# A change to a kernel

A Trainium2 kernel in raw Bass. Each change is traced through the code before it is run; then its result is given, and at the end why.

## The inputs

From the reference program:

~~~python
kernel_name = 'mk_conv_seq_d4_conv_nhwc256_ffa9a0'
~~~

The reference program's inputs, by name, type and shape:

~~~text
x: float32 [2, 64, 64, 256]
L0_conv_Wq: float32 [256, 256]
L0_conv_Wk: float32 [256, 256]
L0_conv_Wv1: float32 [256, 256]
L0_conv_Wv2: float32 [256, 256]
L0_conv_Wo: float32 [256, 256]
L0_conv_ln_agg_g: float32 [256]
L0_conv_ln_agg_b: float32 [256]
L0_conv_W1: float32 [256, 512]
L0_conv_b1: float32 [512]
L0_conv_W2: float32 [512, 256]
L0_conv_b2: float32 [256]
L0_conv_ln_out_g: float32 [256]
L0_conv_ln_out_b: float32 [256]
L1_conv_ln_gamma: float32 [256]
L1_conv_ln_beta: float32 [256]
L1_conv_w_q: float32 [256, 256]
L1_conv_b_q: float32 [256]
L1_conv_w_k: float32 [256, 256]
L1_conv_b_k: float32 [256]
L1_conv_w_v: float32 [256, 256]
L1_conv_b_v: float32 [256]
L1_conv_w_p: float32 [256, 256]
L1_conv_b_p: float32 [256]
L2_conv_Wq: float32 [256, 256]
L2_conv_Wk: float32 [256, 256]
L2_conv_Wv1: float32 [256, 256]
L2_conv_Wv2: float32 [256, 256]
L2_conv_Wo: float32 [256, 256]
L2_conv_ln_agg_g: float32 [256]
L2_conv_ln_agg_b: float32 [256]
L2_conv_W1: float32 [256, 512]
L2_conv_b1: float32 [512]
L2_conv_W2: float32 [512, 256]
L2_conv_b2: float32 [256]
L2_conv_ln_out_g: float32 [256]
L2_conv_ln_out_b: float32 [256]
L3_conv_kernel: float32 [3, 3, 256]
~~~

## The kernel

This version passes the check below. Parts that the changes do not touch are left out, as marked.

~~~python
from contextlib import ExitStack
import numpy as np
import concourse.bass as bass
from concourse import mybir
F32 = mybir.dt.float32
F32R = mybir.dt.float32r
ALU = mybir.AluOpType
ACT = mybir.ActivationFunctionType
AX_X = mybir.AxisListType.X
AX_XY = mybir.AxisListType.XY
P = 128
B, N, E, H = 2, 64, 256, 8
D = E // H
KC = E // P
F = 2 * E
FC = F // P
R = P // D
BANK = 512
PAIRS = N // 2
GROUPS = N // 4
HD = 5
HPOOL = H - HD
CU = 16
REGIONS = E // 64
EPS_TRI = 1e-5
EPS_GLOBAL = 1e-3
TOK = N * N
KT = TOK // P
CHUNK = TOK // BANK
class Step:
    def __init__(self, half, odd, per=2):
        self.half, self.odd, self.per = half, odd, per
    def __add__(self, k):
        return Step(self.half, self.odd + k, self.per)
    def __sub__(self, k):
        return self + -k
    @property
    def slot(self):
        return self.odd % 2
    @property
    def pair(self):
        return self.half + self.odd // 2
    @property
    def number(self):
        return self.half * self.per + self.odd
CREDIT = 96
def after(step, per=1, nth=None):
    return step.number * per + (per if nth is None else nth) + CREDIT
def slot_after(step, dmas=1):
    return (step.pair + 1) * (16 * dmas) + CREDIT
def quarter(sems, n):
    return list(sems)[n::4]
def credit_share(eng, sems, n):
    for sem in quarter(sems, n):
        eng.sem_inc(sem, CREDIT)
# ... lines 56 to 88 left out
def inverse_root(eng, lib, variance, root, to, tmp, sem, step):
    lib.reciprocal(to, root).then_inc(sem, 1)
    eng.wait_ge(sem, after(step, 5, 1))
    lib.tensor_tensor(tmp, to, to, ALU.mult).then_inc(sem, 1)
# ... lines 93 to 97 left out
    lib.tensor_tensor(to, to, tmp, ALU.mult).then_inc(sem, 1)
    eng.wait_ge(sem, after(step, 5))
def high_part(lib, to, of):
    return lib.tensor_copy(to, of)
def triangle_layer(nc, consts, x, w, out, name):
    with ExitStack() as ctx:
        def sb(what, shape):
            return ctx.enter_context(nc.sbuf_tensor(f"{name}_{what}", shape, F32))
        def sem(what):
            return ctx.enter_context(nc.semaphore(f"{name}_{what}"))
        psum = ctx.enter_context(nc.psum_tensor(f"{name}_psum", [P, 8, BANK], F32))
        eye = consts["eye"][:, :]
        wv1, wo = sb("wv1", [P, KC, E]), sb("wo", [P, REGIONS, E])
        w1, w2 = sb("w1", [P, KC, F]), sb("w2", [P, FC, E])
        agg_g, agg_b, b1 = sb("agg_g", [P, KC]), sb("agg_b", [P, KC]), sb("b1", [P, FC])
        out_g, out_b, b2 = sb("out_g", [P, E]), sb("out_b", [P, E]), sb("b2", [P, KC])
        row_mask = sb("row_mask", [P, 2])
        v2 = sb("v2", [P, E, N])
        scores = sb("scores", [P, R * N, N])
# ... lines 117 to 145 stand in the diff
        stats1, stats2 = small[:, 48:54], small[:, 54:60]
        root, near, rstd, shift = (small[:, 60 + 2 * k:62 + 2 * k] for k in range(4))
        eps = small[:, 70:71]
        x_toks = x.rearrange("b (s i) j c -> b s (i j) c", i=2)
        x_cols = x.rearrange("b r (s j) c -> b s j r c", j=2)
# ... lines 151 to 158 stand in the diff
                 "probs_ready", "a_mm", "a_copy", "d_ready", "p_ready", "unit_mm",
                 "o_copy", "wo_mm", "h0_ready", "stats1", "mean1", "stats2",
                 "mean2", "root", "rstd", "hn_ready", "hT_mm", "hT_copy", "w1_mm",
                 "relu_ready", "w2_mm", "on_ready", "scaled", "out_ready", "out_stored",
                 "settled", "sp_settled")
        s = {k: sem(k) for k in names}
        with nc.Block() as block:
            @block.gpsimd
            def _(pool):
                credit_share(pool, s.values(), 0)
            @block.scalar
            def _(act):
                credit_share(act, s.values(), 1)
            @block.sync
            def _(sp):
                credit_share(sp, s.values(), 2)
            @block.vector
            def _(dve):
                credit_share(dve, s.values(), 3)
                for i in range(2):
                    ins = nc.vector.tensor_reduce(row_mask[:, i:i + 1],
                                                  eye.rearrange("p (g i q) -> p i g q", g=4, i=2)[:, i], AX_XY, ALU.add)
                ins.then_inc(mask_made, 1)
# ... lines 182 to 197 stand in the diff
                s_psum = psum[:, 4:8, 0:E]
                @block.sync
                def _(sp):
                    def load(g, i):
                        sp.wait_ge(s["xT_mm"], after(g - 2))
                        for t in range(2):
                            sp.dma_start(x_row[g.slot][:, t, :],
                                         x_toks[bass.ds(b, 1), bass.ds(i * 2 + t, 1)].rearrange("a s p c -> p (a s c)")
                                         ).then_inc(rows_in[g.slot], 16)
                            for j in range(2):
                                sp.dma_start(x_col[g.slot][N * j:N * j + N, t, :],
                                             x_cols[bass.ds(b, 1), bass.ds(i * 2 + t, 1), j].rearrange("a s r c -> r (a s c)")
                                             ).then_inc(cols_in[g.slot], 16)
                    def load_weights(sp):
                        for dst, src in ((wv1, w["Wv1"]), (w1, w["W1"]), (w2, w["W2"])):
                            sp.dma_start(dst[:, :, :], src.rearrange("(k p) n -> p k n", p=P)).then_inc(weights_in, 16)
                        wo_rows = w["Wo"].rearrange("(k q g) n -> g q k n", k=REGIONS, g=4)
                        for g in range(4):
                            for i in range(2):
                                rows = slice(32 * g + 16 * i, 32 * g + 16 * i + 16)
                                sp.dma_start(wo[rows, :, :], wo_rows[g]).then_inc(weights_in, 16)
                        for dst, src in ((agg_g, w["ln_agg_g"]), (agg_b, w["ln_agg_b"]), (b1, w["b1"]), (b2, w["b2"])):
                            sp.dma_start(dst[:, :], src.rearrange("(k p) -> p k", p=P), allow_slow_non_contiguous=True).then_inc(weights_in, 16)
                        for dst, src in ((out_g, w["ln_out_g"]), (out_b, w["ln_out_b"])):
                            sp.dma_start(dst[:, :], src.rearrange("(a n) -> a n", a=1).to_broadcast([P, E])).then_inc(weights_in, 16)
# ... lines 223 to 229 stand in the diff
                        for u in range(2):
                            load(Step(half + i, 2 + u), i * 2 + 2 + u)
                    sp.wait_ge(weights_in, (b + 1) * (16 * WEIGHTS))
# ... lines 233 to 350 stand in the diff
            ND, NPL = len(ORDINAL["D"]), len(ORDINAL["P"])
            LOW = P
            LAST_LOW = ORDINAL["D"][LOW // CU - 1]
            A, OW, T, V, Y, X, Z = (0, 1), 2, 3, 4, 5, 6, 7
            HALF = PAIRS // 2
            moments = psum[:, X, E:E + 4]
            mean_of, var_of = (moments.rearrange("p (a b) -> p b a", b=2)[:, k] for k in range(2))
            tmp1, tmp2 = (psum[:, X, E + 4 + 2 * k:E + 6 + 2 * k] for k in range(2))
            h0 = psum[:, Y, 0:E]
            def first_channel(u):
                e = UNITS[u]
                return (0 if e == "D" else HD * D) + ORDINAL[e].index(u) * CU
# ... lines 363 to 374 left out
            def single_steps(eng, body):
                first = b * PAIRS
                def straight(n):
                    body(Step(first, n, 1), n + 1 < PAIRS, 0 <= n < PAIRS, 0 <= n - 1 < PAIRS,
# ... lines 379 to 381 left out
                with eng.Fori(2, PAIRS - 2) as n:
                    body(Step(first + n, 0, 1), True, True, True, True, n)
                for n in range(PAIRS - 2, PAIRS + 2):
                    straight(n)
            def after_root(n, nth=5, per=5):
                return (n.number + b - 1) * per + nth + CREDIT
# ... lines 388 to 394 left out
            with nc.Block() as block:
                @block.sync
                def _(sp):
                    def load_pair(m, i):
                        sp.wait_ge(s["pairT_mm"], after(m - 1))
                        sp.dma_start(x_pair, x_toks[bass.ds(b, 1), bass.ds(i, 1)].rearrange("a s p c -> p (a s c)")
                                     ).then_inc(s["pair_in"], 16)
                    def load_res(m, i):
                        sp.wait_ge(s["h0_ready"], after(m - 1))
                        sp.dma_start(x_res, x_toks[bass.ds(b, 1), bass.ds(i, 1)].rearrange("a s p c -> p (a s c)")
                                     ).then_inc(s["res_in"], 16)
                    def store(m, i):
                        sp.wait_ge(s["out_ready"], after(m))
                        sp.dma_start(out_toks[bass.ds(b, 1), bass.ds(i, 1)].rearrange("a s p c -> p (a s c)"),
                                     on).then_inc(s["out_stored"], 16)
# ... lines 410 to 427 left out
                def _(pe):
                    def unit(n, u):
                        if UNITS[u] == "D":
                            k = ORDINAL["D"].index(u)
                            pe.wait_ge(s["d_ready"], after(n, ND, k + 1))
                            src = prod_d[k % 2]
                        else:
                            k = ORDINAL["P"].index(u)
                            pe.wait_ge(s["p_ready"], after(n, NPL, k + 1))
                            src = prod_p[k % 2]
# ... lines 438 to 442 left out
                        for at_ in range(CU):
                            c = first_channel(u) + at_
                            region, g = c // N, c % 4
                            mm = nc.tensor.matmul(psum[32 * g:32 * g + 32, OW, region * N:region * N + N],
                                                  v1_diag[:, c * 32:c * 32 + 32], src[:, at_ * N:at_ * N + N],
                                                  start=(u == 0 and at_ < 4), stop=(u == NU - 1 and at_ >= CU - 4),
                                                  skip_group_check=True)
                        mm.then_inc(s["unit_mm"], 1)
                    def body(n, prep, units, dense, last, i):
                        nxt, prv, old = n + 1, n - 1, n - 2
# ... lines 453 to 455 left out
                        if dense:
                            pe.wait_ge(s["o_copy"], after(prv))
                            pe.wait_ge(s["hT_copy"], after(prv - 1))
                            for k in range(REGIONS):
# ... lines 460 to 501 left out
                        if dense:
                            pe.wait_ge(s["hn_ready"], after(prv))
# ... lines 504 to 509 left out
                        if dense:
                            pe.wait_ge(s["hT_copy"], after(prv))
                            pe.wait_ge(s["relu_ready"], after(prv - 1))
# ... lines 513 to 524 left out
                def _(act):
                    def body(n, prep, units, dense, last, i):
                        nxt, prv, old = n + 1, n - 1, n - 2
                        if last:
                            act.wait_ge(s["w1_mm"], after(old))
                            act.wait_ge(s["w2_mm"], after(old - 1))
                            for f in range(FC):
                                ins = nc.scalar.activation(reluT[:, f * P:f * P + P], psum[:, Z, f * P:f * P + P],
                                                           ACT.Relu, bias=b1[:, f:f + 1])
                            ins.then_inc(s["relu_ready"], 1)
                        if prep:
                            act.wait_ge(s["a_copy"], after(nxt - 1))
                            for c in range(2 * R):
                                r, ii = divmod(c, 2)
                                ins = nc.scalar.activation(
# ... lines 540 to 543 left out
                            ins.then_inc(s["exp_ready"], 1)
                        if dense or last:
                            if dense:
                                act.wait_ge(s["mean1"], after(prv))
# ... lines 548 to 550 left out
                        if prep:
                            act.wait_ge(s["pairT_mm"], after(nxt))
                            act.wait_ge(s["v1_mm"], after(nxt - 1))
                            nc.scalar.activation(x_pairT, psum[:, V, 0:E], ACT.Copy).then_inc(s["pairT_copy"], 1)
                        if dense:
                            act.wait_ge(s["rstd"], after_root(n, 5))
                            act.wait_ge(s["hT_mm"], after(prv - 1))
# ... lines 558 to 571 left out
                        if dense:
                            act.wait_ge(s["hT_mm"], after(prv))
                            act.wait_ge(s["w2_mm"], after(prv - 1))
                            for k in range(KC):
                                ins = nc.scalar.activation(hT[:, k * P:k * P + P], psum[:, Y, k * P:k * P + P], ACT.Identity,
                                                           bias=agg_b[:, k:k + 1], scale=agg_g[:, k:k + 1])
                            ins.then_inc(s["hT_copy"], 1)
                        if prep:
                            act.wait_ge(s["v1_mm"], after(nxt))
                            act.wait_ge(s["v1_diag_zero"], b + 1 + CREDIT)
                            act.wait_ge(s["unit_mm"], after(nxt - 1, NU, LAST_LOW + 1))
                            put_v1(0).then_inc(s["v1_low"], 1)
                        if units:
                            act.wait_ge(s["unit_mm"], after(n, NU))
                            act.wait_ge(s["wo_mm"], after(n - 1))
                            for ii in range(2):
                                ins = nc.scalar.activation(o_sb[:, :, ii, :],
                                                           psum[:, OW, 0:E].rearrange("p (k j) -> p k j", k=REGIONS),
                                                           ACT.Copy, scale=row_mask[:, ii:ii + 1])
                            ins.then_inc(s["o_copy"], 1)
# ... lines 592 to 594 left out
                    def put_v1(upper):
                        for ii in range(2):
                            rows = slice(N * ii, N * ii + N)
                            first = v1_diag[rows, LOW * 32 * upper + 16 * ii:]
                            to = bass.AP(first.tensor, first.offset,
                                         [list(first.ap[0]), [64 * 32, 2], [4 * 32 + 1, 16], [32, 4]])
                            ins = nc.scalar.activation(to, psum[rows, V, E + LOW * upper:E + LOW * upper + LOW].rearrange(
# ... lines 602 to 605 left out
                def _(dve):
# ... lines 607 to 614 left out
                    def body(n, prep, units, dense, last, i):
                        nxt, prv, old = n + 1, n - 1, n - 2
                        if isinstance(i, int) and i == -1:
                            nc.vector.memset(psum[:, X, E:E + 8], 1.0).then_inc(s["small_set"], 1)
                            nc.vector.memset(eps, EPS_TRI).then_inc(s["small_set"], 1)
                            dve.wait_ge(s["small_set"], b * 2 + 2 + CREDIT)
# ... lines 621 to 623 left out
                        if dense:
                            dve.wait_ge(s["wo_mm"], after(prv))
                            dve.wait_ge(s["res_in"], slot_after_each(prv))
                            dve.wait_ge(s["hT_mm"], after(prv - 1))
                            nc.vector.tensor_tensor(h0, h0, x_res, ALU.add).then_inc(s["h0_ready"], 1)
# ... lines 629 to 640 left out
                        if dense:
                            dve.wait_ge(s["h0_ready"], after(prv))
# ... lines 643 to 646 left out
                        if dense:
                            dve.wait_ge(s["stats1"], after(prv))
# ... lines 649 to 657 left out
                        if dense or last:
# ... lines 659 to 665 left out
                            dve.wait_ge(s["hn_ready"], after(prv - 1))
# ... lines 667 to 674 left out
                    nc.vector.tensor_tensor(b1[:, :], b1[:, :], psum[:, Z, 0:FC], ALU.subtract).then_inc(b1_made, 1)
# ... lines 676 to 680 left out
                def _(pool):
# ... lines 682 to 690 left out
                    def body(n, prep, units, dense, last, i):
                        old = n - 2
                        if isinstance(i, int) and i == -1:
                            nc.gpsimd.memset(v1_diag, 0.0).then_inc(s["v1_diag_zero"], 1)
                        if units:
                            for u in range(0, 6):
                                unit(n, u)
                        if last:
                            pool.wait_ge(s["on_ready"], after(old))
                            nc.gpsimd.tensor_tensor(on, on, out_g[:, :], ALU.mult).then_inc(s["scaled"], 1)
                            pool.wait_ge(s["scaled"], after(old))
                            nc.gpsimd.tensor_tensor(on, on, out_b[:, :], ALU.add
                                                    ).then_inc(s["out_ready"], 1)
                    pair_steps(pool, body)
        clear(nc, [weights_in, mask_made, b1_mm, b1_made, b_made, *s.values()])
def global_layer(nc, consts, x, w, xn_dram, q_dram, out):
# ... lines 707 to 710 left out
    with ExitStack() as ctx:
        def sb(what, shape, dtype=F32):
            return ctx.enter_context(nc.sbuf_tensor(f"global_{what}", shape, dtype))
        def sem(what):
            return ctx.enter_context(nc.semaphore(f"global_{what}"))
        psum = ctx.enter_context(nc.psum_tensor("global_psum", [P, 8, BANK], F32))
        eye = consts["eye"][:, :]
        wq, wk, wv, wp = (sb(k, [P, KC, E]) for k in ("wq", "wk", "wv", "wp"))
# ... lines 719 to 726 left out
        work = sb("work", [P, 10816])
        at = [0]
        def part(n):
            at[0] += n
            return work[:, at[0] - n:at[0]]
# ... lines 732 to 739 left out
        at[0] = 0
        rows = [part(TOK) for _ in range(2)]
        qT = [part(KC * P).rearrange("p (k n) -> p k n", k=KC) for _ in range(2)]
# ... lines 743 to 764 left out
        with nc.Block() as block:
            @block.sync
            def _(sp):
                n = 0
                for dst, src in ((wq, w["w_q"]), (wk, w["w_k"]), (wv, w["w_v"]), (wp, w["w_p"])):
                    sp.dma_start(dst[:, :, :], src.rearrange("(k p) n -> p k n", p=P)).then_inc(weights_in, 16)
                    n += 1
                for dst, src in ((bq, w["b_q"]), (bk, w["b_k"]), (bv, w["b_v"])):
                    sp.dma_start(dst[:, :], src.rearrange("(k p) -> p k", p=P), allow_slow_non_contiguous=True).then_inc(weights_in, 16)
                    n += 1
                for dst, src in ((gamma, w["ln_gamma"]), (beta, w["ln_beta"]), (bp, w["b_p"])):
                    sp.dma_start(dst[:, :], src.rearrange("(a n) -> a n", a=1).to_broadcast([P, E])).then_inc(weights_in, 16)
# ... lines 777 to 805 left out
            def _(dve):
# ... lines 807 to 811 left out
                nc.vector.tensor_copy(wv[:, :, :], psum[:, 1, :].rearrange("p (k n) -> p k n", k=KC)).then_inc(fold_copy, 1)
# ... lines 813 to 817 left out
        with nc.Fori(0, B) as b:
# ... lines 819 to 827 left out
            with nc.Block() as block:
                @block.sync
                def _(sp):
# ... lines 831 to 834 left out
                    def store(g, i):
# ... lines 836 to 838 left out
                        sp.wait_ge(s["q_copy"], after(g, KC))
# ... lines 840 to 857 left out
                def _(dve):
                    def norm(g):
                        dve.wait_ge(x_loaded[g.slot], slot_after(g))
                        dve.wait_ge(s["centred"], after(g - 1, T4))
                        for t in range(T4):
                            ins = nc.vector.bn_stats(stats[:, 6 * t:6 * t + 6], x_in[g.slot][:, t, :])
                        ins.then_inc(s["stats"], 1)
                        dve.wait_ge(s["stats"], after(g))
                        settle(dve, s["settled"])
                        for t in range(T4):
                            ins = nc.vector.bn_aggr(mv[:, 2 * t:2 * t + 2], stats[:, 6 * t:6 * t + 6])
                        ins.then_inc(s["mean"], 1)
# ... lines 870 to 875 left out
                        for t in range(T4):
                            nc.vector.tensor_scalar(centred[:, t, :], x_in[g.slot][:, t, :], mv[:, 2 * t:2 * t + 1],
                                                    rstd[:, t:t + 1], ALU.subtract, ALU.mult).then_inc(s["centred"], 1)
                    def body(g, i, norms, ahead, now):
                        if norms:
                            norm(g + 2)
                        if now:
                            keys, tiles = bass.ds(i * BANK, BANK), bass.ds(i * T4, T4)
                            dve.wait_ge(s["k_sum"], after(g, KC))
                            high_part(nc.vector, k_high[:, :, keys], k_sum).then_inc(s["k_high"], 1)
                            dve.wait_ge(s["v_mm"], after(g))
                            v_psum = psum[:, 6:8, :].rearrange("p a (t c) -> p (a t) c", c=E)
                            high_part(nc.vector, v_high[:, tiles, :], v_psum).then_inc(s["v_high"], 1)
                            dve.wait_ge(s["v_high"], after(g))
                            nc.vector.tensor_tensor(v_low[:, tiles, :], v_psum, v_high[:, tiles, :].bitcast(F32), ALU.subtract
                                                    ).then_inc(s["v_low"], 1)
# ... lines 892 to 894 left out
                    def body(g, i, low):
                        pool.wait_ge(s["centred"], after(g, T4))
                        pool.wait_ge(xn_stored[(g - 2).slot], slot_after(g - 2))
                        pool.wait_ge(s["xT_mm"], after(g - 2))
                        nc.gpsimd.tensor_tensor(xn[g.slot], centred, gamma[:, :].unsqueeze(1).to_broadcast([P, T4, E]),
                                                ALU.mult).then_inc(s["scaled"], 1)
                        pool.wait_ge(s["scaled"], after(g))
                        nc.gpsimd.tensor_tensor(xn[g.slot], xn[g.slot], beta[:, :].unsqueeze(1).to_broadcast([P, T4, E]),
                                                ALU.add).then_inc(s["xn_ready"], 1)
                        if low:
                            split(g - 2, i - 2)
# ... lines 906 to 919 left out
                def _(pe):
                    def project(to, wt, g):
                        for m in range(KC):
                            for k in range(KC):
                                mm = nc.tensor.matmul(psum[:, to + m, :], wt[:, k, m * P:m * P + P], xnT[g.slot][:, k, :],
                                                      start=(k == 0), stop=(k == KC - 1))
                        return mm
# ... lines 927 to 951 left out
                    def body(g, i, norms, ahead, now):
                        if now:
                            act.wait_ge(s["q_mm"], after(g))
                            act.wait_ge(q_stored[(g - 2).slot], slot_after(g - 2, KC))
                            for k in range(KC):
                                nc.scalar.activation(qT_out[g.slot][:, k, :], psum[:, 2 + k, :], ACT.Identity,
                                                     bias=bq[:, k:k + 1]).then_inc(s["q_copy"], 1)
                        if norms:
                            act.wait_ge(s["variance"], after(g + 2))
                            nc.scalar.activation(root, variance, ACT.Sqrt).then_inc(s["root"], 1)
                        if now:
                            act.wait_ge(s["k_mm"], after(g))
                            act.wait_ge(s["k_low"], after(g - 1))
                            for k in range(KC):
                                nc.scalar.activation(k_sum[:, k, :], psum[:, 4 + k, :], ACT.Identity,
                                                     bias=bk[:, k:k + 1]).then_inc(s["k_sum"], 1)
                        if ahead:
                            act.wait_ge(s["xT_mm"], after(g + 1))
                            act.wait_ge(s["v_mm"], after(g - 1))
                            for k in range(KC):
                                nc.scalar.activation(xnT[(g + 1).slot][:, k, :], psum[:, k, :], ACT.Copy).then_inc(s["xT_copy"], 1)
# ... lines 973 to 987 left out
            with nc.Block() as block:
# ... lines 989 to 1022 left out
                def _(pe):
                    def body(n, scores, probs, dense, i):
                        nxt, prv = n + 1, n - 1
# ... lines 1026 to 1066 left out
                def _(act):
                    def body(n, scores, probs, dense, i):
                        nxt, prv = n + 1, n - 1
                        for c in range(CHUNK):
                            if scores:
                                act.wait_ge(s["scores_mm"], after(nxt, CHUNK, c + 1))
                                if c == 0:
                                    act.wait_ge(s["pT_mm"], after(nxt - 2, CHUNK))
                                nc.scalar.activation(rows[nxt.slot][:, c * BANK:(c + 1) * BANK], psum[:, SB[c % 2], :],
                                                     ACT.Copy).then_inc(s["scores_copy"], 1)
                        if scores:
                            act.wait_ge(s["neg_max"], after(nxt))
                            for e in range(EXPS):
                                part_ = rows[nxt.slot][:, e * (TOK // EXPS):(e + 1) * (TOK // EXPS)]
                                nc.scalar.activation(part_, part_, ACT.Exp, bias=neg_max[nxt.slot], scale=scale,
                                                     accum_out=sums[nxt.slot][:, e:e + 1]).then_inc(s["exp_ready"], 1)
                    tile_steps(act, body)
                @block.vector
                def _(dve):
# ... lines 1086 to 1092 left out
                    def body(n, scores, probs, dense, i):
                        nxt, prv = n + 1, n - 1
# ... lines 1095 to 1108 left out
                        for at_, op in enumerate(ORDER):
                            what, c = op[0], int(op[1:])
# ... lines 1111 to 1148 left out
def conv_layer(nc, consts, x, taps, out):
    G = N // 8
    NP = N + 2
    with ExitStack() as ctx:
        def sb(what, shape):
            return ctx.enter_context(nc.sbuf_tensor(f"conv_{what}", shape, F32))
        def sem(what):
            return ctx.enter_context(nc.semaphore(f"conv_{what}"))
        psum = ctx.enter_context(nc.psum_tensor("conv_psum", [P, 8, BANK], F32))
# ... lines 1158 to 1188 left out
        with nc.Fori(0, B) as b:
# ... lines 1190 to 1198 left out
            with nc.Block() as block:
# ... lines 1200 to 1221 left out
                def _(pe):
                    def body(g, i, ahead, now):
# ... lines 1224 to 1232 left out
                        if now:
# ... lines 1234 to 1236 left out
                            for t in range(4):
                                for k in range(KC):
                                    to = psum[:, 4 + 2 * g.slot + t // 2, (t % 2) * E + k * P:(t % 2) * E + k * P + P]
# ... lines 1240 to 1248 left out
                    def body(g, i, ahead, now):
                        if now:
                            act.wait_ge(s["image_copy"], rows_in(g, i))
                            act.wait_ge(s["back_mm"], after(g - 2))
                            for q, (dy, dx) in enumerate(PROD):
                                for k in range(KC):
                                    nc.scalar.activation(prod[g.slot][:, q, k, :].rearrange("p (r c) -> p r c", c=N),
                                                         img[:, k, bass.ds(i * 8 + dy, 8), dx:dx + N], ACT.Copy,
                                                         scale=tap[:, k, dy * 3 + dx:dy * 3 + dx + 1]).then_inc(s["products"], 1)
                        if ahead:
                            nxt = g + 2
                            act.wait_ge(s["xT_mm"], after(nxt))
                            for k in range(KC):
                                nc.scalar.activation(img[:, k, bass.ds((i + 2) * 8 + 1, 8), 1:N + 1],
                                                     psum[:, 2 * nxt.slot + k, :].rearrange("p (r c) -> p r c", c=N), ACT.Copy
                                                     ).then_inc(s["image_copy"], 1)
                        if now and (not isinstance(i, int) or i > 0):
                            send(g - 1)
# ... lines 1267 to 1275 left out
                def _(dve):
                    def body(g, i, ahead, now):
                        if now:
                            dve.wait_ge(s["image_copy"], rows_in(g, i))
                            dve.wait_ge(s["back_mm"], after(g - 2))
                            for a, (dy, dx) in enumerate(SUMS):
                                for k in range(KC):
                                    to = acc[g.slot][:, k, :].rearrange("p (r c) -> p r c", c=N)
                                    plus = img[:, k, bass.ds(i * 8 + 1, 8), 1:N + 1] if a == 0 else to
                                    if a:
                                        dve.wait_ge(s["summed"], after(g, NS, (a - 1) * KC + k + 1))
                                    nc.vector.scalar_tensor_tensor(
                                        out=to, in0=img[:, k, bass.ds(i * 8 + dy, 8), dx:dx + N],
                                        scalar=tap[:, k, dy * 3 + dx:dy * 3 + dx + 1], in1=plus,
                                        op0=ALU.mult, op1=ALU.add).then_inc(s["summed"], 1)
# ... lines 1291 to 1293 left out
    q_dram = nc.dram_tensor("qT", (B, KC, P, TOK), F32).ap()
# ... lines 1295 to 1325 left out
~~~

## The check

Each version is built for the chip and then run in the instruction-level simulator with its race detector on. The run must end, and the outputs must be finite and agree with the reference within bounds. A version can fail by a data race, a semaphore race, a deadlock, NaN or inf, wrong values, a read of memory that it has not written, or a refusal by the build. The simulator fills memory that was never written with NaN and refuses most reads of bytes that still belong to an earlier tile. The race detector takes semaphore waits and drains, with what follows from them, as order. Queue order serves between TensorE's matmuls and transposes, except in the row-tile case below; on another engine it does not order a compute instruction's write after an earlier compute instruction's read, whatever the distance. It also counts as data races, when nothing orders them, two engines on one PSUM bank and 32-partition quadrant, reads included; two matmuls from different row tiles of one tiling mode into one bank and quadrant; and two Pool instructions in which different Q7 cores both read or both write the same 16 partitions, the cores being counted from each operand's start partition. A wait on an engine's compute instruction covers its earlier compute instructions. Most reads of SBUF or PSUM bytes last written under another tensor's name are refused, padding included.

## Change 1, to the kernel above

~~~diff
--- before.py
+++ after.py
@@ -117,29 +117,6 @@
         scores_i = scores[:, :, :].rearrange("p (r i) l -> p r i l", r=R)
         neg_max = sb("neg_max", [P, R * N])[:, :]
         neg_max_i = neg_max.rearrange("p (r i) -> p r i", r=R)
-        work = sb("work", [P, 15744])
-        at = [0]
-        def part(n):
-            at[0] += n
-            assert at[0] <= 15744
-            return work[:, at[0] - n:at[0]]
-        x_row = [part(2 * E).rearrange("p (t c) -> p t c", t=2) for _ in range(2)]
-        x_col = [part(2 * E).rearrange("p (t c) -> p t c", t=2) for _ in range(2)]
-        rowT = part(KC * 2 * P).rearrange("p (k n) -> p k n", k=KC)
-        colT = [part(KC * 4 * N).rearrange("p (k n) -> p k n", k=KC) for _ in range(2)]
-        kT = [part(2 * 2 * P).rearrange("p (t n) -> p t n", t=2) for _ in range(2)]
-        qT = [part(2 * 2 * P).rearrange("p (t n) -> p t n", t=2) for _ in range(2)]
-        wq, wk, wv2 = (part(KC * E).rearrange("p (k n) -> p k n", k=KC) for _ in range(3))
-        group_max = part(R * N)
-        at[0] = 0
-        v1_diag = part(E * 32)
-        prod_d = [part(CU * N) for _ in range(2)]
-        prod_p = [part(CU * N) for _ in range(2)]
-        a_sb = [part(HPOOL * N) for _ in range(2)]
-        probs = part(2 * R * N)
-        x_pair, x_res, x_pairT, hn, hT, on = (part(E) for _ in range(6))
-        o_sb = part(REGIONS * P).rearrange("p (k i j) -> p k i j", k=REGIONS, i=2)
-        reluT = part(F)
         small = sb("small", [P, 80])
         sums = [small[:, 16 + 8 * k:24 + 8 * k] for k in range(2)]
         inv = small[:, 40:48]
@@ -151,8 +128,8 @@
         out_toks = out.rearrange("b (s i) j c -> b s (i j) c", i=2)
         weights_in, mask_made, b1_mm, b1_made, b_made = (sem(k) for k in ("weights_in", "mask_made", "b1_mm", "b1_made", "b_made"))
         WEIGHTS = 17
-        names = ("qkv_in", "rows_in0", "rows_in1", "cols_in0", "cols_in1", "xT_mm", "rowT_copy",
-                 "colT_copy", "v2_mm", "v2_copy", "qk_mm", "kT_copy", "q_copy",
+        names = ("qkv_in", "rows_in0", "rows_in1", "cols_in0", "cols_in1", "w_high", "w_low", "xT_mm", "row_high",
+                 "row_low", "col_high", "col_low", "v2_mm", "v2_copy", "q_mm", "k_mm", "kT_copy", "q_copy",
                  "scores_mm", "scores_copy", "group_max", "maxima",
                  "pair_in", "res_in", "v1_diag_zero", "small_set", "pairT_mm",
                  "pairT_copy", "v1_mm", "v1_low", "v1_high", "exp_ready", "inv_ready",
@@ -182,16 +159,30 @@
                 dve.wait_ge(mask_made, 1)
         rows_in, cols_in = (s["rows_in0"], s["rows_in1"]), (s["cols_in0"], s["cols_in1"])
         with nc.Fori(0, B) as b:
+            first = ExitStack()
+            def tile(what, shape, dtype=F32):
+                return first.enter_context(nc.sbuf_tensor(f"{name}_{what}", shape, dtype))
+            x_row = [tile(f"x_row{k}", [P, 2, E]) for k in range(2)]
+            x_col = [tile(f"x_col{k}", [P, 2, E]) for k in range(2)]
+            kT = [tile(f"kT{k}", [P, 2, 2 * P]) for k in range(2)]
+            qT = [tile(f"qT{k}", [P, 2, 2 * P])[:, :, :] for k in range(2)]
+            wq, wk, wv2 = (tile(what, [P, KC, E]) for what in ("wq", "wk", "wv2"))
+            wq_high, wk_high, wv2_high, wq_low, wk_low, wv2_low = (
+                tile(f"{what}_{part}", [P, KC, E], F32R) for part in ("high", "low") for what in ("wq", "wk", "wv2"))
+            row_high, row_low, col_high, col_low = (
+                [tile(f"{what}{k}", [P, KC, E], F32R)[:, :, :] for k in range(2)] for what in ("row_high", "row_low", "col_high", "col_low"))
+            group_max = tile("group_max", [P, R * N])[:, :]
             def group_steps(eng, body):
                 half = b * (GROUPS // 2)
-                body(Step(half, -1), None)
-                for g in range(2):
-                    body(Step(half, g), (0, g))
+                body(Step(half, -1), 0, True, False, False, False)
+                body(Step(half, 0), 0, True, True, False, False)
+                body(Step(half, 1), 1, True, True, True, False)
                 with eng.Fori(0, GROUPS // 2 - 2) as i:
                     for u in range(2):
-                        body(Step(half + i, 2 + u), (i, 2 + u))
-                for g in (GROUPS - 2, GROUPS - 1):
-                    body(Step(half, g), (0, g))
+                        body(Step(half + i, 2 + u), i * 2 + 2 + u, True, True, True, True)
+                body(Step(half, GROUPS - 2), GROUPS - 2, True, True, True, True)
+                body(Step(half, GROUPS - 1), GROUPS - 1, False, True, True, True)
+                body(Step(half, GROUPS), GROUPS, False, False, True, True)
             with nc.Block() as block:
                 t_bank, qk_bank = (0, 1), (2, 3)
                 v2_psum = psum[:, 4, :].rearrange("p (a n) -> p a n", a=2)
@@ -223,7 +214,7 @@
                     half = b * (GROUPS // 2)
                     load(Step(half, 0), 0)
                     for dst, src in ((wq, w["Wq"]), (wk, w["Wk"]), (wv2, w["Wv2"])):
-                        sp.dma_start(dst, src.rearrange("(k p) n -> p k n", p=P)).then_inc(s["qkv_in"], 16)
+                        sp.dma_start(dst[:, :, :], src.rearrange("(k p) n -> p k n", p=P)).then_inc(s["qkv_in"], 16)
                     load(Step(half, 1), 1)
                     load_weights(sp)
                     with sp.Fori(0, GROUPS // 2 - 1) as i:
@@ -233,118 +224,160 @@
                     settle(sp, s["sp_settled"])
                 @block.tensor
                 def _(pe):
-                    def body(g, where):
-                        nxt = g + 1
-                        if where is None or g.odd < GROUPS - 1:
+                    def project(bank, wt, xt):
+                        for t in range(2):
+                            for k in range(KC):
+                                for at_, (wp, xp) in enumerate(((0, 0), (0, 1), (1, 0))):
+                                    mm = nc.tensor.matmul(psum[:, bank, t * 2 * P:(t + 1) * 2 * P],
+                                                          wt[wp][:, k, t * P:t * P + P], xt[xp][:, k],
+                                                          start=(k == 0 and at_ == 0), stop=(k == KC - 1 and at_ == 2))
+                        return mm
+                    def body(g, i, ahead, now, score, most):
+                        nxt, prv = g + 1, g - 1
+                        if now:
+                            if isinstance(i, int) and i == 0:
+                                pe.wait_ge(s["w_high"], b + 1 + CREDIT)
+                                pe.wait_ge(s["w_low"], b + 1 + CREDIT)
+                            pe.wait_ge(s["col_high"], after(g))
+                            pe.wait_ge(s["col_low"], after(g))
+                            pe.wait_ge(s["scores_copy"], after(g - 2))
+                            pe.wait_ge(s["v2_copy"], after(prv))
+                            xc, wv = (col_high[g.slot], col_low[g.slot]), (wv2_high, wv2_low)
+                            for a in range(2):
+                                for k in range(KC):
+                                    for at_, (xp, wp) in enumerate(((0, 0), (0, 1), (1, 0))):
+                                        mm = nc.tensor.matmul(v2_psum[:, a, :], xc[xp][:, k, a * P:(a + 1) * P], wv[wp][:, k, :],
+                                                              start=(k == 0 and at_ == 0), stop=(k == KC - 1 and at_ == 2))
+                            mm.then_inc(s["v2_mm"], 1)
+                        if ahead:
                             pe.wait_ge(rows_in[nxt.slot], slot_after(nxt, 2))
                             pe.wait_ge(cols_in[nxt.slot], slot_after(nxt, 4))
-                            pe.wait_ge(s["rowT_copy"], after(nxt - 1))
-                            pe.wait_ge(s["colT_copy"], after(nxt - 1))
+                            pe.wait_ge(s["row_low"], after(g))
+                            pe.wait_ge(s["col_low"], after(g))
                             for bank, src in ((t_bank[0], x_row[nxt.slot]), (t_bank[1], x_col[nxt.slot])):
                                 for k in range(KC):
                                     for t in range(2):
                                         c = (k * 2 + t) * P
                                         mm = nc.tensor.transpose(psum[:, bank, c:c + P], src[:, t, k * P:k * P + P], eye)
                             mm.then_inc(s["xT_mm"], 1)
-                        if where is not None:
-                            pe.wait_ge(s["scores_copy"], after(g - 1))
-                            for a in range(2):
-                                for k in range(KC):
-                                    mm = nc.tensor.matmul(v2_psum[:, a, :], colT[g.slot][:, k, a * P:(a + 1) * P],
-                                                          wv2[:, k, :], start=(k == 0), stop=(k == KC - 1))
-                            mm.then_inc(s["v2_mm"], 1)
-                        if where is None or g.odd < GROUPS - 1:
-                            if where is None:
-                                pe.wait_ge(s["qkv_in"], (b + 1) * 48 + CREDIT)
-                            pe.wait_ge(s["rowT_copy"], after(nxt))
-                            pe.wait_ge(s["colT_copy"], after(nxt))
-                            pe.wait_ge(s["kT_copy"], after(nxt - 1))
-                            pe.wait_ge(s["q_copy"], after(nxt - 1))
-                            for bank, wt, src in ((qk_bank[0], wq, colT[nxt.slot]),
-                                                  (qk_bank[1], wk, rowT[:, :, :])):
-                                for t in range(2):
-                                    for k in range(KC):
-                                        mm = nc.tensor.matmul(psum[:, bank, t * 2 * P:(t + 1) * 2 * P],
-                                                              wt[:, k, t * P:t * P + P], src[:, k],
-                                                              start=(k == 0), stop=(k == KC - 1))
-                            mm.then_inc(s["qk_mm"], 1)
-                        if where is not None:
-                            pe.wait_ge(s["kT_copy"], after(g))
-                            pe.wait_ge(s["q_copy"], after(g))
-                            pe.wait_ge(s["v2_copy"], after(g))
+                        if now:
+                            pe.wait_ge(s["q_copy"], after(prv))
+                            project(qk_bank[0], (wq_high[:, :, :], wq_low[:, :, :]), (col_high[g.slot], col_low[g.slot])
+                                    ).then_inc(s["q_mm"], 1)
+                        if score:
+                            if now:
+                                pe.wait_ge(s["v2_copy"], after(g))
+                            pe.wait_ge(s["kT_copy"], after(prv))
+                            pe.wait_ge(s["q_copy"], after(prv))
+                            pe.wait_ge(s["scores_copy"], after(prv - 1))
                             for l in range(4):
                                 for r in range(R):
                                     for t in range(2):
                                         rows = slice(D * r, D * r + D)
                                         mm = nc.tensor.matmul(s_psum[N * t:N * t + N, r, l * N:l * N + N],
-                                                              kT[g.slot][rows, t, l * N:l * N + N],
-                                                              qT[g.slot][rows, t, l * N:l * N + N],
+                                                              kT[prv.slot][rows, t, l * N:l * N + N],
+                                                              qT[prv.slot][rows, t, l * N:l * N + N],
                                                               start=True, stop=True, tile_position=(D * r, N * t))
                             mm.then_inc(s["scores_mm"], 1)
+                        if now:
+                            pe.wait_ge(s["kT_copy"], after(prv))
+                            pe.wait_ge(s["row_high"], after(g))
+                            pe.wait_ge(s["row_low"], after(g))
+                            project(qk_bank[1], (wk_high[:, :, :], wk_low[:, :, :]), (row_high[g.slot], row_low[g.slot])
+                                    ).then_inc(s["k_mm"], 1)
                     group_steps(pe, body)
                 @block.scalar
                 def _(act):
-                    def body(g, where):
-                        nxt = g + 1
-                        if where is None or g.odd < GROUPS - 1:
-                            act.wait_ge(s["xT_mm"], after(nxt))
-                            act.wait_ge(s["qk_mm"], after(nxt - 1))
-                            nc.scalar.activation(rowT[:, :, :], psum[:, t_bank[0], :].rearrange("p (k n) -> p k n", k=KC),
-                                                 ACT.Copy).then_inc(s["rowT_copy"], 1)
-                        if where is not None:
-                            i, u = where
+                    act.wait_ge(s["qkv_in"], (b + 1) * 48 + CREDIT)
+                    for to, of in ((wv2_high, wv2), (wq_high, wq), (wk_high, wk)):
+                        ins = nc.scalar.activation(to[:, :, :], of[:, :, :], ACT.Copy)
+                    ins.then_inc(s["w_high"], 1)
+                    def body(g, i, ahead, now, score, most):
+                        nxt, prv = g + 1, g - 1
+                        if now:
                             act.wait_ge(s["v2_mm"], after(g))
                             for odd in range(2):
                                 of = v2_psum[N * odd:N * odd + N, :, :]
                                 for twice in range(2):
                                     rows = slice(N * twice, N * twice + N)
-                                    to = v2[rows, :, bass.ds((i * 2 + u) * 4, 4)].rearrange("p n (a b) -> p b n a", b=2)[:, odd]
+                                    to = v2[rows, :, bass.ds(i * 4, 4)].rearrange("p n (a b) -> p b n a", b=2)[:, odd]
                                     ins = nc.scalar.activation(to, of.rearrange("p a n -> p n a"), ACT.Copy)
                             ins.then_inc(s["v2_copy"], 1)
-                        if where is None or g.odd < GROUPS - 1:
-                            act.wait_ge(s["qk_mm"], after(nxt))
-                            act.wait_ge(s["scores_mm"], after(nxt - 2))
-                            nc.scalar.activation(kT[nxt.slot][:, :, :],
+                        if ahead:
+                            act.wait_ge(s["xT_mm"], after(nxt))
+                            act.wait_ge(s["k_mm"], after(prv))
+                            nc.scalar.activation(row_high[nxt.slot], psum[:, t_bank[0], :].rearrange("p (k n) -> p k n", k=KC),
+                                                 ACT.Copy).then_inc(s["row_high"], 1)
+                        if score:
+                            act.wait_ge(s["scores_mm"], after(prv))
+                            nc.scalar.activation(scores_i[:, :, :, bass.ds((i - 1) * 4, 4)],
+                                                 s_psum.rearrange("p r (l i) -> p r i l", l=4), ACT.Copy
+                                                 ).then_inc(s["scores_copy"], 1)
+                        if now:
+                            act.wait_ge(s["k_mm"], after(g))
+                            act.wait_ge(s["scores_mm"], after(g - 2))
+                            nc.scalar.activation(kT[g.slot][:, :, :],
                                                  psum[:, qk_bank[1], :].rearrange("p (t n) -> p t n", t=2),
                                                  ACT.Copy).then_inc(s["kT_copy"], 1)
-                        if where is not None:
-                            act.wait_ge(s["scores_mm"], after(g))
-                            nc.scalar.activation(scores_i[:, :, :, bass.ds((i * 2 + u) * 4, 4)],
-                                                 s_psum.rearrange("p r (l i) -> p r i l", l=4), ACT.Copy
-                                                 ).then_inc(s["scores_copy"], 1)
                     group_steps(act, body)
                 @block.vector
                 def _(dve):
-                    def body(g, where):
-                        nxt = g + 1
-                        if where is None or g.odd < GROUPS - 1:
+                    def body(g, i, ahead, now, score, most):
+                        nxt, prv = g + 1, g - 1
+                        if ahead:
                             dve.wait_ge(s["xT_mm"], after(nxt))
-                            dve.wait_ge(s["v2_mm"], after(nxt - 2))
-                            nc.vector.tensor_copy(colT[nxt.slot], psum[:, t_bank[1], :].rearrange("p (k n) -> p k n", k=KC)
-                                                  ).then_inc(s["colT_copy"], 1)
-                        if where is not None and where[1] > 0:
-                            max_over_l(g - 1, where[0], where[1] - 1)
-                        if where is None or g.odd < GROUPS - 1:
-                            dve.wait_ge(s["qk_mm"], after(nxt))
-                            dve.wait_ge(s["scores_mm"], after(nxt - 2))
-                            nc.vector.tensor_copy(qT[nxt.slot], psum[:, qk_bank[0], :].rearrange("p (t n) -> p t n", t=2)
+                            dve.wait_ge(s["q_mm"], after(prv))
+                            dve.wait_ge(s["k_mm"], after(prv))
+                            rowT, colT = (psum[:, bank, :].rearrange("p (k n) -> p k n", k=KC) for bank in t_bank)
+                            high_part(nc.vector, col_high[nxt.slot], colT).then_inc(s["col_high"], 1)
+                            dve.wait_ge(s["col_high"], after(nxt))
+                            nc.vector.tensor_tensor(col_low[nxt.slot], colT, col_high[nxt.slot].bitcast(F32), ALU.subtract
+                                                    ).then_inc(s["col_low"], 1)
+                            dve.wait_ge(s["row_high"], after(nxt))
+                            nc.vector.tensor_tensor(row_low[nxt.slot], rowT, row_high[nxt.slot].bitcast(F32), ALU.subtract
+                                                    ).then_inc(s["row_low"], 1)
+                        if most:
+                            max_over_l(g - 2, i - 2)
+                        if now:
+                            dve.wait_ge(s["q_mm"], after(g))
+                            dve.wait_ge(s["scores_mm"], after(g - 2))
+                            nc.vector.tensor_copy(qT[g.slot], psum[:, qk_bank[0], :].rearrange("p (t n) -> p t n", t=2)
                                                   ).then_inc(s["q_copy"], 1)
-                    def max_over_l(g, i, u):
+                    def max_over_l(g, i):
                         dve.wait_ge(s["scores_copy"], after(g))
                         dve.wait_ge(s["maxima"], after_maxima(g - 1))
-                        nc.vector.tensor_reduce(group_max, scores[:, :, bass.ds((i * 2 + u) * 4, 4)], AX_X, ALU.max
+                        nc.vector.tensor_reduce(group_max, scores[:, :, bass.ds(i * 4, 4)], AX_X, ALU.max
                                                 ).then_inc(s["group_max"], 1)
                         dve.wait_ge(s["group_max"], after(g))
                         nc.vector.tensor_tensor(neg_max, neg_max, group_max, ALU.max).then_inc(s["maxima"], 1)
                     def after_maxima(g):
                         return g.number + 2 * b + 2 + CREDIT
                     nc.vector.memset(neg_max, float(np.finfo(np.float32).min)).then_inc(s["maxima"], 1)
+                    dve.wait_ge(s["w_high"], b + 1 + CREDIT)
+                    for to, of, high in ((wv2_low, wv2, wv2_high), (wq_low, wq, wq_high), (wk_low, wk, wk_high)):
+                        ins = nc.vector.tensor_tensor(to[:, :, :], of[:, :, :], high[:, :, :].bitcast(F32), ALU.subtract)
+                    ins.then_inc(s["w_low"], 1)
                     group_steps(dve, body)
                     last = Step(b * (GROUPS // 2), GROUPS - 1)
-                    max_over_l(last, 0, GROUPS - 1)
+                    max_over_l(last, GROUPS - 1)
                     dve.wait_ge(s["maxima"], after_maxima(last))
                     nc.vector.tensor_scalar(neg_max, neg_max, -1.0 / float(np.sqrt(D)), None, ALU.mult
                                             ).then_inc(s["maxima"], 1)
+            first.close()
+            work = sb("work", [P, 15744])
+            at = [0]
+            def part(n):
+                at[0] += n
+                assert at[0] <= 15744
+                return work[:, at[0] - n:at[0]]
+            v1_diag = part(E * 32)
+            prod_d = [part(CU * N) for _ in range(2)]
+            prod_p = [part(CU * N) for _ in range(2)]
+            a_sb = [part(HPOOL * N) for _ in range(2)]
+            probs = part(2 * R * N)
+            x_pair, x_res, x_pairT, hn, hT, on = (part(E) for _ in range(6))
+            o_sb = part(REGIONS * P).rearrange("p (k i j) -> p k i j", k=REGIONS, i=2)
+            reluT = part(F)
             UNITS = "DDDPDPDPDPDDPDPD"
             NU = len(UNITS)
             ORDINAL = {e: [u for u, what in enumerate(UNITS) if what == e] for e in "DP"}
~~~

### Trace

1. Hunks in order.
 - Removes the shared `work` carve-up from the top of the function.
 - Semaphores: `rowT_copy`, `colT_copy`, `qk_mm` go; eight come (`w_high`, `w_low`, `row_high`, `row_low`, `col_high`, `col_low`, `q_mm`, `k_mm`).
 - Inside `Fori(0, B)`: first-phase tiles on `ExitStack` `first`, F32R high and low parts, and a new `group_steps` running bodies -1 to 16.
 - The qkv DMA destinations become `dst[:, :, :]`.
 - PE, ACT and DVE bodies are rewritten. Scores lag one group and maxima lag two. Banks are 0, 1 (transposes), 2, 3 (q, k) and 4 to 7 (v2, scores).
 - `first.close()`, then `work` and the second-phase parts.

2. Space. With R = 4 and KC = 2, the bytes per partition are: `x_row`, `x_col`, `kT`, `qT` at 4096 each = 16384; three weights 6144; six weight parts 12288; eight row/col parts 16384; `group_max` 1024. The sum is 52224, below `work` at 15744*4 = 62976, which takes the same place after the close. The peak does not grow. Semaphores rise by five to about sixty-five.

3. Does reuse of the bytes expose a read under an old name? The tiles cover 13056 floats. In `work`, `v1_diag` ends at 8192, `prod_d` at 10240, `prod_p` at 12288, `a_sb` at 12672 and `probs` at 13184; `x_pair` to `reluT` lie above, so the store's source `on` is not overlapped if both start at one base. The old first phase used 7424 floats, all inside `v1_diag`. An unwritten read in `prod_*`, `a_sb` or `probs` would therefore already have met never-written memory there, and `nc.gpsimd.memset(v1_diag, 0.0)` covers the rest. On the way back, `wq`, `x_row` and `x_col` are filled by DMA, and every high, low, `kT`, `qT` and `group_max` is written whole before its read.

4. Are first-phase accesses finished before `work` is written? The final DVE `tensor_scalar` waits `maxima` of group 15, which follows `scores_copy`(15), `scores_mm`(15) and, earlier on PE, `k_mm`(15) and `q_mm`(15). PE waited there on `kT_copy`, `q_copy`, `row_low` and `col_low`. Everything touching these tiles is in that chain. The block edge and `settle` body are partly left out; they stood between the phases before.

5. Counts per b. The range is -1, 0, 1, six trips of two (2 to 13), 14, 15, 16. `ahead` holds in -1 to 14, giving sixteen `xT_mm`, `row_*` and `col_*`. `now` holds in 0 to 15, giving sixteen `v2_mm`, `q_mm`, `k_mm` and copies. `score` holds in 1 to 16, sixteen. `most` covers groups 0 to 14 and the tail covers 15. With `number` = 16b + odd, `after` matches at b = 1. At b = 0, `after(g - 2)` for g = 0 is 95, met by the credit of 96. `after_maxima` is 18b + g + 2: memset, sixteen groups and the scale make eighteen per b.

6. Loop indices. At i = 5, u = 1 the body gets 13, `Step(half + 5, 3)`: number 13, slot 1, and `nxt` has pair half + 7, slot 0. `slot_after(nxt, 2)` is (half + 8)*32 + 96, the count after group 14's load. Scores are written at (i-1)*4, 60 for i = 16; maxima read (i-2)*4, 56 there and 60 in the tail. In bounds.

7. Banks 0 and 1: can ACT and DVE meet in bank 0? ACT copies `row_high`; DVE's `row_low` follows `dve.wait_ge(s["row_high"], after(nxt))`. Bank 1 has DVE alone. PE's next transposes wait `row_low`(g) and `col_low`(g), which covers all four reads. Closed.

8. Banks 2 and 3: `project` for q waits `q_copy`(prv), and for k waits `kT_copy`(prv). Each bank has one reader. Within a bank the t groups run one after the other, so the bits that the second `start` clears belong to a finished sum, as the Trainium skill's PSUM page requires.

9. Bank 4 is shared by `v2_psum` and `s_psum` r = 0. Take g = 5. v2(5) waits `scores_copy`(3) and `v2_copy`(4); the last scores issued were group 3's. Scores(4) then wait `v2_copy`(5), `scores_copy`(3), `kT_copy`(4) and `q_copy`(4). At g = 16 `now` is false, but v2(15) was waited for in body 15. No two engines and no two tiling shapes overlap there unordered. The scores' row tiles write bank 4 + r, one bank each.

10. SBUF reuse, slot of group 6 in body 5. ACT writes `row_high`(6) after `k_mm`(4), which followed `row_low`(4), so DVE's read of the old part is done too. DVE writes `col_high`(6) after `q_mm`(4) and `k_mm`(4); v2(4) precedes q(4) on PE, whose matmuls complete in program order, so a wait on the later one covers it. `col_low` reads `col_high` after its own wait. `kT` and `qT` wait `scores_mm`(g-2). `group_max` is rewritten only after `maxima` of the previous group. `x_row` loads wait `xT_mm`(g-2).

11. Weights. ACT waits `qkv_in` at (b+1)*48 + 96 and signals `w_high` on the last of three copies; DVE waits for it, then signals `w_low`; PE waits for both at i = 0 with `now` true. Body -1 has i = 0 too but `now` is false. The transposes of group 0 need no weights.

12. Could the skew deadlock? In body g, PE runs v2(g), transposes(g+1), q(g), scores(g-1), k(g). ACT's `row_high`(g+1) needs the transposes and `k_mm`(g-1). ACT's `scores_copy`(g-1) comes next, then `kT`(g) after `k_mm`(g). PE's scores(g-1) need `kT_copy`(g-1), the end of ACT's body g-1, and `v2_copy`(g), the start of ACT's body g. DVE reaches `q_copy`(g) after `row_low`(g+1) and `scores_copy`(g-2). PE needs it only in body g+1. All edges point backwards. Body 16 needs only `kT_copy`(15) and `q_copy`(15).

13. Operands and values. Both matmul operands are F32R, written by ACT or DVE into F32R tiles. `bitcast(F32)` feeds the subtraction, as in the global layer. Each subtraction of a transpose has one PSUM input, which the skill's limit of one allows. The unpacking order `wq_high, wk_high, wv2_high, wq_low, ...` matches the generator. The three products drop only low times low, a small term.

14. Weighing. The riskiest new access is v2 into bank 4 beside the lagged scores; `scores_copy` after(g-2) and `v2_copy` after(g) close it. Second is the wider reuse of `work`, which rests on the block edge between the phases. What remains is the F32R output of ACT and the left-out block edges. The forecast is a pass.

Verdict before the run: it passes the check (chance of passing: 83 in 100).

### Result

The version passed the check.

## Why change 1 passed

A near version failed with a data race:

~~~text
PsumBankConflict: PSUM bank conflict (core 0): PE WRITE(tri0_psum) and the earlier Activation READ(tri0_psum) both use PSUM bank 4, partitions 0-31, and nothing orders them: the earlier instruction is Activation instruction #6 and engine PE is only synchronized with Activation instructions through #4.
Prior Instruction I-1037 : ACT Activation out=[dt.float32@tri0_v2_set+1048576:[[16384, 64], [64, 256], [2, 2]]] in=[dt.float32@tri0_psum_set+2048:[[4096, 64], [1, 256], [256, 2]], 0, 1, 0] func=ActivationFunctionType.Copy 
[cut]
~~~

From that version to this one:

~~~diff
--- before.py
+++ after.py
@@ -242,4 +242,5 @@
                             pe.wait_ge(s["col_low"], after(g))
                             pe.wait_ge(s["scores_copy"], after(g - 2))
+                            pe.wait_ge(s["v2_copy"], after(prv))
                             xc, wv = (col_high[g.slot], col_low[g.slot]), (wv2_high, wv2_low)
                             for a in range(2):
~~~

The easiest place to break is PSUM bank 4. PE writes `v2_psum` there, ACT reads it in `v2_copy`, and the scores for r = 0 use it too. By the rule stated with the check, two engines on one bank and 32-partition quadrant are a race when nothing orders them. The skill's PSUM page calls such a collision a hardware error.

In most bodies the order comes from elsewhere: scores(g-1) wait `v2_copy` after(g), so by body g+1 PE has seen that copy. Body 0 has no scores. In body 1, `col_high`, `col_low` and `scores_copy` after(g - 2) say nothing of `v2_copy`(0): DVE signals `col_low`(1) before it waits on `row_high`(1). Transposes(2) wait `row_low`(1), but only after v2(1) is issued. The line `pe.wait_ge(s["v2_copy"], after(prv))` closes this gap.

The near version lacks only that line. Its message fits: the ACT read at offset 2048 (4*512) writes partition 64 onward of `v2`, the second of four copies. Counting three weight copies and `row_high`(0) as #1 to #4, it is #6, and PE is synchronized through #4. That the pair is v2(1) with `v2_copy`(0) is likely, since the PE instruction is cut off.

The trace in hindsight. The forecast was right. Step 9 decided it: it gives v2(5) its wait on `v2_copy`(4), which is the line the near version lacks. Its example g = 5 hides why that line matters, because scores already waited `v2_copy`(4) in body 4; body 1 is the case that needs it.

Step 14 is false where it says "`scores_copy` after(g-2) and `v2_copy` after(g) close it": body 0 has no scores, so for v2(1) only `v2_copy` after(prv) closes it. Step 12 is not exact in its last sentence: body 16 also waits `scores_copy`(14), through `pe.wait_ge(s["scores_copy"], after(prv - 1))`; ACT signals that before `kT_copy`(15), so no deadlock follows. Step 13's "Both matmul operands are F32R" holds for the v2, q and k products only; the scores still multiply the F32 tiles `kT` and `qT`.

Recounted and right: 52224 bytes, 13056 and 7424 floats, sixty-five semaphores, eighteen `maxima` per b, 95 against 96. Step 4 rested partly on left-out lines (block edges); the pass settles those and the F32R doubt for the simulator.

To carry over. When scores are moved one group later and share a PSUM bank with another product, check the first bodies, where the skipped scores take their wait with them, not only a steady trip.
